# A change to a kernel

A Trainium2 kernel in raw Bass for eight cores. Each change is traced through the code before it is run; then its result is given, and at the end why.

## The inputs

From the reference program:

~~~python
kernel_name = 'mk_xattn_ffn_d1_seqx_r8_41d876'
~~~

The reference program's inputs, by name, type and shape, before any split over the cores:

~~~text
x: float32 [4, 256, 256]
ctx_1024: float32 [4, 256, 128]
L0_xattn_in_proj_w: float32 [256, 128]
L0_xattn_conv_w: float32 [256, 4]
L0_xattn_conv_b: float32 [256]
L0_xattn_x_proj_w: float32 [40, 256]
L0_xattn_dt_proj_w: float32 [256, 8]
L0_xattn_dt_proj_b: float32 [256]
L0_xattn_A_log: float32 [256, 16]
L0_xattn_D: float32 [256]
L0_ffn_wg: float32 [8, 256]
L0_ffn_gate_w: float32 [8, 256, 512]
L0_ffn_up_w: float32 [8, 256, 512]
L0_ffn_down_w: float32 [8, 512, 256]
L0_ffn_shared_gate_w: float32 [256, 512]
L0_ffn_shared_up_w: float32 [256, 512]
L0_ffn_shared_down_w: float32 [512, 256]
~~~

## The kernel

This version passes the check below. Parts that the changes do not touch are left out, as marked.

~~~python
from contextlib import ExitStack
import concourse.bass as bass
from concourse import mybir
F32 = mybir.dt.float32
F32R = mybir.dt.float32r
BF16 = mybir.dt.bfloat16
ALU = mybir.AluOpType
ACT = mybir.ActivationFunctionType
AX_X = mybir.AxisListType.X
P = 128
CORES = 8
B = 4
L = 256
OWN = 128
WIN = 2 * OWN
DM = 128
H = 256
KH = H // P
NS = 16
DR = 8
DC = 4
I = 512
IC = I // P
E = 8
EPS = 1e-5
BC = 2 * NS
SHARED = E
NG = 4
GROUPS = NS // NG
UNITS = [(k, g) for k in range(KH) for g in range(GROUPS)]
BLOCKS = WIN // P
KINDS = 3
GATE, UP, DOWN = range(KINDS)
TAP_ORDER = [(0, 1), (0, 2), (1, 1), (0, 3), (1, 2), (1, 3)]
MAT = KH * I
EXPERTS = [SHARED] + list(range(E))
STEPS = len(EXPERTS)
RAW = 8
SPLIT = 8
PLAIN_DOWNS = (1, 3, 5, 7)
RING = 3
FIRST_MATS = 3
assert IC * H == MAT and WIN == L and BLOCKS == 2
def use_order():
    order = []
    for i in range(STEPS + 2):
        if i < STEPS:
            order += [(i, GATE), (i, UP)]
        if i >= 2:
            order.append((i - 2, DOWN))
    return order
ORDER = use_order()
MATS = len(ORDER)
PLACE = {m: n for n, m in enumerate(ORDER)}
WHOLE = [PLACE[0, GATE], PLACE[0, UP]]
PLAIN = {PLACE[i, DOWN]: n for n, i in enumerate(PLAIN_DOWNS)}
SPLITS = [n for n in range(MATS) if n not in WHOLE and n not in PLAIN]
TURN = {n: j for j, n in enumerate(SPLITS)}
def highs_by(i):
    return min(len(SPLITS), SPLIT + sum(n <= PLACE[i, UP] + (i >= 2) for n in SPLITS))
def lows_of_hid(i):
    return sum(d not in PLAIN_DOWNS for d in range(i + 1))
HI_IN_UNIT = [1, 0, 1, 0, 0, 0, 1, 0]
C_CTX = 0
C_INW = C_CTX + DC - 1 + WIN
C_TAPS = C_INW + H
C_CONVB = C_TAPS + KH * DC
C_FIRST = C_CONVB + KH
C_XPW = C_FIRST
C_IDENT = C_XPW + KH * BC
C_LIVE = C_IDENT + P
C_ALOG = C_LIVE + 1
C_D = C_ALOG + KH * NS
C_RANK = C_D + KH
C_WG = C_RANK + E
C_END = C_WG + KH * E
T_DT, T_X, T_BIAS, T_END = range(0, 4 * H, H)
def build(nc, xz, xo, params, dt_w, weights, c_wire, out):
    with ExitStack() as stack:
        def sb(name, shape, dt=F32):
            return stack.enter_context(nc.sbuf_tensor(name, shape, dt))
        def sem(name):
            return stack.enter_context(nc.semaphore(name))
        par = sb("par", [P, C_END])
        dtw = sb("dtw", [DR, T_END])
        xz_sb = sb("xz_sb", [P, KH, H])
        xo_sb = sb("xo_sb", [P, H])
# ... lines 88 to 95 left out
        xp_w = par[:, C_XPW:C_IDENT].rearrange("p (k c) -> p k c", k=KH)
        ident = par[:, C_IDENT:C_LIVE]
        live = par[:, C_LIVE:C_ALOG]
        a_log = par[:, C_ALOG:C_D]
# ... lines 100 to 102 left out
        filler = sb("filler", [P, I], BF16)
        eps = sb("eps", [P, 1])
        ones_row = sb("ones_row", [1, P])
        live_half = sb("live_half", [P, 1])
        a_neg = sb("a_neg", [P, KH * NS])
        d_half = sb("d_half", [P, KH])
        diag_d = sb("diag_d", [P, KH, P])
        conv = sb("conv", [P, KH, WIN])
        tanh_u = sb("tanh_u", [P, KH, WIN])
        u2 = sb("u2", [P, KH, WIN])
        step_map = sb("step_map", [P, KH, H])
        c_rows = sb("c_rows", [NS, OWN])
        c_all = sb("c_all", [P, NS, OWN])
        b_t = sb("b_t", [P, BLOCKS, NS])
# ... lines 117 to 126 left out
        stats = sb("stats", [P, 2 * KH, 6])
        mv = sb("mv", [P, KH + 1, 2])
        neg_half_v = sb("neg_half_v", [P, KH + 1])
        lnv = sb("lnv", [P, KH + 1])
        rstd = sb("rstd", [P, KH + 1])
        nr = sb("nr", [P, KH + 1])
        root = sb("root", [P, KH + 1])
        half_root = sb("half_root", [P, KH])
        shift = sb("shift", [P, KH])
        whole_shift = sb("whole_shift", [P, KH])
        neg_mean = sb("neg_mean", [P, KH])
        z = sb("z", [P, KH, OWN])
        gate2 = sb("gate2", [P, KH, OWN])
        gate_t = sb("gate_t", [P, H])
        tanh_z = sb("tanh_z", [P, KH, OWN])
        xo_sum = sb("xo_sum", [P, 1])
        y_sum = sb("y_sum", [P, KH])
        sum0 = sb("sum0", [P, 1])
        mean = sb("mean", [P, 1])
        half_scale = sb("half_scale", [P, 1])
        x1 = sb("x1", [P, H])
        xc = sb("xc", [P, H])
        xc_t = sb("xc_t", [P, KH, P])
        xc_hi = sb("xc_hi", [P, KH, P], F32R)
        xc_lo = sb("xc_lo", [P, KH, P], F32R)
# ... lines 152 to 154 left out
        both = sb("both", [P, E])
        wts = sb("wts", [P, E + 1])
        def flat(buf, i):
            return buf[:, :, :].rearrange("p n t -> p (n t)")[:, i * I:(i + 1) * I]
# ... lines 159 to 165 left out
        ps_drive = [stack.enter_context(nc.psum_tensor(f"drives{i}", [P, 2 * I], F32)) for i in range(2)]
        bank = [ps_drive[i // 2][:, i % 2 * I:(i % 2 + 1) * I] for i in range(4)]
        bank += [stack.enter_context(nc.psum_tensor(f"bank{i}", [P, I], F32))[:, :] for i in range(4, 8)]
        ps_conv = bank[0:2]
        ps_xdbl = bank[0]
        ps_map = bank[2].rearrange("p (k c) -> p k c", k=KH)
        ps_ut = [bank[at][:, from_col:from_col + BLOCKS * P].rearrange("p (b c) -> p b c", b=BLOCKS)
                 for at, from_col in ((1, 0), (5, H))]
        ps_gt = bank[5][:, H:]
        ps_filler = bank[3]
        ps_step = [bank[at][:, 0:BLOCKS * P].rearrange("p (b c) -> p b c", b=BLOCKS) for at in (4, 7)]
        ps_c = bank[4]
        ps_y = [bank[5], bank[6]]
        ps_bt = bank[6][:, H:H + BLOCKS * NS]
        ps_delta = bank[6:8]
        ps_xct = bank[2:4]
        ps_logits = bank[3][:, 0:E]
# ... lines 183 to 190 left out
        par_in, par2_in, dtw_in = sem("par_in"), sem("par2_in"), sem("dtw_in")
# ... lines 192 to 196 left out
        whole_in = [sem(f"whole_in{m}") for m in (GATE, UP)]
        out_stored = sem("out_stored")
        filler_set, eps_set, ones_set, zeros_set = sem("filler_set"), sem("eps_set"), sem("ones_set"), sem("zeros_set")
        live_done, map_made, map_done = sem("live_done"), sem("map_made"), sem("map_done")
        a_exp_done, a_neg_done = sem("a_exp_done"), sem("a_neg_done")
        d_half_done, diag_d_done = sem("d_half_done"), sem("diag_d_done")
        xin_done, tap0_done = sem("xin_done"), sem("tap0_done")
        taps_done = [sem(f"taps_done{k}") for k in range(KH)]
        tanh_u_done, u_done = sem("tanh_u_done"), sem("u_done")
        xdbl_done, bt_done, ut_done = sem("xdbl_done"), sem("bt_done"), sem("ut_done")
        c_rows_done, c_copied = sem("c_rows_done"), sem("c_copied")
        b_t_done, half_diag_done, diag_b_done = sem("b_t_done"), sem("half_diag_done"), sem("diag_b_done")
        dtp_done, abs_done, exp_done, step_w_done, ln_done = sem("dtp_done"), sem("abs_done"), sem("exp_done"), sem("step_w_done"), sem("ln_done")
        q_done, t_done, delta_done, du_done, turned_done = sem("q_done"), sem("t_done"), sem("delta_done"), sem("du_done"), sem("turned_done")
# ... lines 211 to 213 left out
        zstats_link, zmv_done, zn_link, z_done = sem("zstats_link"), sem("zmv_done"), sem("zn_link"), sem("z_done")
        vneg_done, shift_done, tanh_z_done, gate2_done = sem("vneg_done"), sem("shift_done"), sem("tanh_z_done"), sem("gate2_done")
        root_done, lnv_done, rstd_done = sem("root_done"), sem("lnv_done"), sem("rstd_done")
        gt_done, gate_t_done = sem("gt_done"), sem("gate_t_done")
        xo_sum_done, gated_y_done, sum0_done, mean_done = sem("xo_sum_done"), sem("gated_y_done"), sem("sum0_done"), sem("mean_done")
        xc_done, xc_stats_done, mv_done, var_done = sem("xc_done"), sem("xc_stats_done"), sem("mv_done"), sem("var_done")
        xct_done, xc_hi_done, xc_lo_done, xc_t_done, x1_done = sem("xct_done"), sem("xc_hi_done"), sem("xc_lo_done"), sem("xc_t_done"), sem("x1_done")
        post_link, half_scale_done = sem("post_link"), sem("half_scale_done")
        logits_done, shifted_done, prob_done = sem("logits_done"), sem("shifted_done"), sem("prob_done")
# ... lines 223 to 230 left out
        def _(sp):
            sp.dma_start(par[:, 0:C_FIRST], params[:, 0:C_FIRST]).then_inc(par_in, 16)
            sp.dma_start(dtw[:, :], dt_w).then_inc(dtw_in, 16)
            sp.dma_start(par[:, C_FIRST:], params[:, C_FIRST:]).then_inc(par2_in, 16)
            sp.dma_start(xo_sb[:, :], xo).then_inc(xo_in, 16)
            sp.dma_start(xz_sb[:, :, :], xz.rearrange("(k p) h -> p k h", p=P)).then_inc(xz_in, 16)
            for n, (i, m) in enumerate(ORDER):
                if n == FIRST_MATS:
                    sp.wait_ge(c_rows_done, 1)
                    sp.dma_start(c_wire, c_rows[:, :]).then_inc(c_sent, 16)
                    sp.wait_ge(c_sent, 16)
# ... lines 242 to 259 left out
        def _(pe):
            def keep_warm(count, bank_of=ps_filler, cols=I):
                for _ in range(count):
                    nc.tensor.matmul(bank_of[:, 0:cols], filler[:, 0:P], filler[:, 0:cols], start=True, stop=True)
            pe.wait_ge(filler_set, 1)
            keep_warm(8)
            pe.wait_ge(par_in, 16)
            for k in range(KH):
                nc.tensor.matmul(ps_conv[k][:, 0:DC - 1 + WIN], in_w[:, k * P:(k + 1) * P], ctx,
# ... lines 269 to 276 left out
                for b in range(BLOCKS):
                    nc.tensor.matmul(ps_step[k][:, b, :], ones_row[:, :], dtw[0:1, T_BIAS + k * P:T_BIAS + (k + 1) * P],
                                     start=(b == 0), stop=False, skip_group_check=True)
            for k, j in TAP_ORDER:
                pe.wait_ge(taps_done[k], j)
                keep_warm(2, cols=3 * P)
            def turn_u(k):
                for b in range(BLOCKS):
                    mm = nc.tensor.transpose(ps_ut[k][:, b, :], u2[:, k, b * P:(b + 1) * P], ident)
                mm.then_inc(ut_done, 1)
            def add_step(k, half):
                for b in range(BLOCKS):
                    mm = nc.tensor.matmul(ps_step[k][:, b, :], u2[:, half, b * P:(b + 1) * P], step_map[:, half, k * P:(k + 1) * P],
                                          start=False, stop=(half == KH - 1), skip_group_check=True)
                return mm
            pe.wait_ge(map_done, 1)
            pe.wait_ge(u_done, 1)
            add_step(0, 0)
            add_step(1, 0)
            pe.wait_ge(u_done, KH)
            add_step(0, 1).then_inc(dtp_done, 1)
            pe.wait_ge(par2_in, 16)
            for b in range(BLOCKS):
                for k in range(KH):
                    mm = nc.tensor.matmul(ps_bt[:, b * NS:(b + 1) * NS], u2[:, k, b * P:(b + 1) * P], xp_w[:, k, NS:],
                                          start=(b == 0 and k == 0), stop=(k == KH - 1), skip_group_check=True)
            mm.then_inc(bt_done, 1)
            add_step(1, 1).then_inc(dtp_done, 1)
            for k in range(KH):
                mm = nc.tensor.matmul(ps_xdbl[0:NS, 0:OWN], xp_w[:, k, 0:NS], u2[:, k, OWN:], start=(k == 0), stop=(k == KH - 1))
            mm.then_inc(xdbl_done, 1)
            turn_u(0)
            turn_u(1)
            keep_warm(2)
            for step in (exp_done, q_done, t_done):
                pe.wait_ge(step, 1)
                keep_warm(2)
            def turn_delta(k):
                pe.wait_ge(delta_done, k + 1)
                pe.wait_ge(b_t_done, 1)
                for b in range(BLOCKS):
                    mm = nc.tensor.transpose(ps_delta[k][:, b * P:(b + 1) * P], delta_t[:, k, b, :], ident)
                mm.then_inc(turned_done, 1)
# ... lines 320 to 335 left out
            def skip(k):
                nc.tensor.matmul(ps_y[k][:, 0:P], u2[:, k, OWN:], diag_d[:, k, :], start=True, stop=False,
                                 skip_group_check=True)
            def add_states(u):
                k, g = UNITS[u]
                pe.wait_ge(*((part_done, u + 1) if u < len(UNITS) - 1 else (last_part_done, 1)))
                for n in range(NG):
                    mm = nc.tensor.matmul(ps_y[k][:, 0:P], part[u % 2][:, n, :], ident, start=False,
                                          stop=(g == GROUPS - 1 and n == NG - 1), is_transpose=True, skip_group_check=True)
                mm.then_inc(y_done, 1)
# ... lines 346 to 370 left out
            pe.wait_ge(scan_done, len(UNITS))
            keep_warm(3)
            add_states(len(UNITS) - 1)
            keep_warm(1)
            pe.wait_ge(gated_y_done, KH)
            keep_warm(2)
            for k in range(KH):
                pe.wait_ge(xc_done, k + 1)
                nc.tensor.transpose(ps_xct[k][:, 0:P], xc[:, k * P:(k + 1) * P], ident).then_inc(xct_done, 1)
            def logits():
                pe.wait_ge(xc_t_done, KH)
                for k in range(KH):
                    mm = nc.tensor.matmul(ps_logits, xc_t[:, k, :], wg[:, k, :], start=(k == 0), stop=(k == KH - 1))
                mm.then_inc(logits_done, 1)
            def project_whole(m):
                pe.wait_ge(whole_in[m], 16)
                for k in range(KH):
                    pe.wait_ge(xc_t_done, k + 1)
                    mm = nc.tensor.matmul((ps_gate if m == GATE else ps_up)[0], xc_t[:, k, :], w_whole[m][:, k * I:(k + 1) * I],
                                          start=(k == 0), stop=(k == KH - 1))
                mm.then_inc(mat_used, 1)
            def project(i, m):
# ... lines 393 to 396 left out
                if i >= 2:
                    pe.wait_ge(*((gated_done, i - 1) if m == GATE else (hid_done, i - 1)))
                elif m == UP:
                    pe.wait_ge(x1_done, 1)
                todo = [(x, w, k) for x, w in [(xc_hi, w_hi), (xc_lo, w_hi), (xc_hi, w_lo)] for k in range(KH)]
                for t, (x, w, k) in enumerate(todo):
                    if i == 1 and m == GATE and w is w_hi:
# ... lines 404 to 420 left out
            def down_plain(i):
                pe.wait_ge(down_in[PLAIN_DOWNS.index(i)], 16)
                pe.wait_ge(hid_hi_done, i + 1)
                for c in range(IC):
                    mm = nc.tensor.matmul(ps_out, hid_hi[i % 2][:, c, :].bitcast(F32),
                                          w_down[PLAIN_DOWNS.index(i)][:, c * H:(c + 1) * H],
                                          start=False, stop=False, skip_group_check=True)
                mm.then_inc(mat_used, 1)
# ... lines 429 to 462 left out
        def _(act):
            def split_hi(j):
                act.wait_ge(w_in[j % RAW], 16 * (j // RAW + 1))
                if j >= SPLIT:
                    act.wait_ge(mat_used, SPLITS[j - SPLIT] + 1)
                nc.scalar.copy(w_hi[j % SPLIT][:, :], w_raw[j % RAW][:, :]).then_inc(w_hi_done, 1)
            def variance_log(at):
                nc.scalar.activation(lnv[:, at], mv[:, at, 1], ACT.Ln, bias=eps[:, :]).then_inc(lnv_done, 1)
            def inverse_root(at, count):
                act.wait_ge(lnv_done, count)
                nc.scalar.activation(rstd[:, at], lnv[:, at], ACT.Exp, scale=-0.5).then_inc(rstd_done, 1)
            def tables(name):
                act.preload_act_table_set(name)
# ... lines 476 to 479 left out
                nc.scalar.activation(conv[:, k, :], ps_conv[k][:, 0:WIN], ACT.Identity, bias=conv_b[:, k:k + 1],
                                     scale=taps[:, k, 0:1]).then_inc(tap0_done, 1)
            act.wait_ge(map_made, 1)
            nc.scalar.mul(step_map[:, :, :], ps_map, 0.5).then_inc(map_done, 1)
            for k in range(KH):
                act.wait_ge(taps_done[k], DC - 1)
                nc.scalar.activation(tanh_u[:, k, :], conv[:, k, :], ACT.Tanh, scale=0.5).then_inc(tanh_u_done, 1)
                if k == 0:
                    act.wait_ge(xo_in, 16)
                    nc.scalar.activation(result[:, :], xo_sb[:, :], ACT.Identity, accum_out=xo_sum[:, :]).then_inc(xo_sum_done, 1)
            tables("natural_log_exp_and_others")
            act.wait_ge(par2_in, 16)
            nc.scalar.activation(a_neg[:, :], a_log, ACT.Exp).then_inc(a_exp_done, 1)
            def step_size(k):
                act.wait_ge(dtp_done, k + 1)
                nc.scalar.activation(step_abs[:, k, :, :], ps_step[k], ACT.Abs).then_inc(abs_done, 1)
            def step_exp(k):
                act.wait_ge(abs_done, k + 1)
                nc.scalar.activation(step_e[:, k, :, :], step_abs[:, k, :, :], ACT.Exp, scale=-1.0).then_inc(exp_done, 1)
            def step_1e(k):
                act.wait_ge(exp_done, k + 1)
                nc.scalar.activation(step_w[:, k, :, :], step_e[:, k, :, :], ACT.Identity, bias=1.0).then_inc(step_w_done, 1)
            def step_log(k):
                act.wait_ge(exp_done, k + 1)
                nc.scalar.activation(step_ln[:, k, :, :], step_e[:, k, :, :], ACT.Ln, bias=1.0).then_inc(ln_done, 1)
# ... lines 505 to 525 left out
            for u, (k, g) in enumerate(UNITS):
# ... lines 527 to 533 left out
                    act.wait_ge(zmv_done, 1)
                    variance_log(slice(0, KH))
                    inverse_root(slice(0, KH), 1)
                if u == 2:
                    tables("exp_and_others")
                if u == GROUPS:
                    act.wait_ge(shift_done, 2)
                    act.wait_ge(xz_in, 16)
                    for half in range(KH):
                        nc.scalar.activation(tanh_z[:, half, :], xz_sb[:, half, 0:OWN], ACT.Tanh, bias=shift[:, half:half + 1],
                                             scale=half_root[:, half:half + 1]).then_inc(tanh_z_done, 1)
                    for half in range(KH):
                        nc.scalar.activation(z[:, half, :], xz_sb[:, half, 0:OWN], ACT.Identity, bias=whole_shift[:, half:half + 1],
                                             scale=root[:, half:half + 1]).then_inc(z_done, 1)
                if u == len(UNITS) - 2:
                    act.wait_ge(gt_done, 1)
                    nc.scalar.mul(gate_t[:, :], ps_gt, 0.5).then_inc(gate_t_done, 1)
            act.wait_ge(c_in[GROUPS - 1], 16)
            nc.scalar.copy(ps_c, c_all[:, NS - NG:, :].rearrange("p n t -> p (n t)")).then_inc(c_copied, 1)
            tables("natural_log_exp_and_others")
            while split < SPLIT:
                split_hi(split)
                split += 1
            for k in range(KH):
# ... lines 558 to 588 left out
        def _(pool):
# ... lines 590 to 592 left out
                ins = nc.gpsimd.memset(decay[i][:, :, 0:1], 0.0)
            ins.then_inc(zeros_set, 1)
            pool.wait_ge(par2_in, 16)
            nc.gpsimd.tensor_scalar(live_half[:, :], live, 0.5, None, ALU.mult).then_inc(live_done, 1)
            nc.gpsimd.tensor_scalar(d_half[:, :], d_skip, 0.5, None, ALU.mult).then_inc(d_half_done, 1)
            pool.wait_ge(d_half_done, 1)
            nc.gpsimd.tensor_tensor(diag_d[:, :, :], ident.unsqueeze(1).to_broadcast([P, KH, P]),
# ... lines 600 to 602 left out
            def z_root():
# ... lines 604 to 611 left out
                pool.wait_ge(zn_link, 3)
                nc.gpsimd.tensor_tensor(r, c, y, ALU.mult).then_inc(root_done, 1)
                pool.wait_ge(root_done, 1)
                nc.gpsimd.tensor_scalar(half_root[:, :], r, 0.5, None, ALU.mult).then_inc(zn_link, 1)
                pool.wait_ge(zn_link, 4)
                nc.gpsimd.tensor_tensor(shift[:, :], neg_mean[:, :], half_root[:, :], ALU.mult).then_inc(shift_done, 1)
                nc.gpsimd.tensor_tensor(whole_shift[:, :], neg_mean[:, :], r, ALU.mult).then_inc(shift_done, 1)
            def b_diagonals(first, some):
                for b in range(BLOCKS):
                    ins = nc.gpsimd.tensor_tensor(diag_b[:, b, first:first + some, :],
                                                  ident.unsqueeze(1).to_broadcast([P, some, P]),
                                                  b_t[:, b, first:first + some].unsqueeze(2).to_broadcast([P, some, P]), ALU.mult)
                return ins
            def split_lo(j, cols=MAT, at=0):
                nc_cols = slice(at, at + cols)
                pool.wait_ge(w_hi_done, j + 1)
                return nc.gpsimd.tensor_tensor(w_lo[j % SPLIT][:, nc_cols], w_raw[j % RAW][:, nc_cols],
                                               w_hi[j % SPLIT][:, nc_cols].bitcast(F32), ALU.subtract)
            def parts(u):
                k, g = UNITS[u]
                pool.wait_ge(c_in[g], 16)
                pool.wait_ge(scan_done, u + 1)
                if u >= 2:
                    pool.wait_ge(y_done, u - 1)
                nc.gpsimd.tensor_tensor(part[u % 2][:, :, :], state[u % RING][:, :, OWN:],
                                        c_all[:, g * NG:(g + 1) * NG, :], ALU.mult).then_inc(part_done, 1)
            def gate_of_z():
                pool.wait_ge(z_done, KH)
                pool.wait_ge(tanh_z_done, KH)
                nc.gpsimd.tensor_tensor(gate2[:, :, :], tanh_z[:, :, :], z[:, :, :], ALU.mult).then_inc(gate2_done, 1)
            pool.wait_ge(b_t_done, 1)
            b_diagonals(0, NG // 2).then_inc(half_diag_done, 1)
# ... lines 644 to 660 left out
        def _(dve):
            links = {}
            def link(ins, chain):
                links[chain.name] = links.get(chain.name, 0) + 1
                ins.then_inc(chain, 1)
                dve.wait_ge(chain, links[chain.name])
# ... lines 667 to 680 left out
            for k in range(KH):
                ins = nc.vector.bn_stats(stats[:, k, :], xz_sb[:, k, :])
            ins.then_inc(zstats_link, 1)
            dve.wait_ge(bt_done, 1)
            dve.wait_ge(live_done, 1)
            nc.vector.tensor_scalar(b_t[:, 0, :], ps_bt[:, 0:NS], live_half[:, :], None, ALU.mult)
            nc.vector.tensor_scalar(b_t[:, 1, :], ps_bt[:, NS:], 0.5, None, ALU.mult).then_inc(b_t_done, 1)
            def step_sum(k):
                dve.wait_ge(exp_done, k + 1)
                nc.vector.scalar_tensor_tensor(out=ps_step[k], in0=ps_step[k], scalar=0.0,
                                               in1=step_e[:, k, :, :], op0=ALU.max, op1=ALU.add).then_inc(q_done, 1)
            def step_rest(k):
                dve.wait_ge(step_w_done, k + 1)
                dve.wait_ge(q_done, k + 1)
                nc.vector.scalar_tensor_tensor(out=ps_step[k], in0=step_w[:, k, :, :], scalar=-1.0,
                                               in1=ps_step[k], op0=ALU.add, op1=ALU.subtract).then_inc(t_done, 1)
            def step_total(k):
                dve.wait_ge(ln_done, k + 1)
                dve.wait_ge(t_done, k + 1)
                nc.vector.tensor_tensor(delta_t[:, k, :, :], step_ln[:, k, :, :], ps_step[k],
                                        ALU.subtract).then_inc(delta_done, 1)
            def step_u(k):
                dve.wait_ge(ut_done, k + 1)
                dve.wait_ge(delta_done, k + 1)
                nc.vector.scalar_tensor_tensor(out=du_t[:, k, :, :], in0=ps_ut[k], scalar=0.5,
                                               in1=delta_t[:, k, :, :], op0=ALU.mult, op1=ALU.mult).then_inc(du_done, 1)
# ... lines 707 to 714 left out
            def last_parts():
                u = len(UNITS) - 1
                dve.wait_ge(c_copied, 1)
                dve.wait_ge(scan_done, u + 1)
                dve.wait_ge(y_done, u - 1)
                nc.vector.tensor_tensor(part[u % 2][:, :, :], state[u % RING][:, :, OWN:],
                                        ps_c.rearrange("p (n t) -> p n t", n=NG), ALU.mult).then_inc(last_part_done, 1)
            def gated_y(k):
                at = slice(k * P, (k + 1) * P)
                dve.wait_ge(y_done, (k + 1) * GROUPS)
                nc.vector.scalar_tensor_tensor(out=ps_y[k][:, 0:P], in0=ps_y[k][:, 0:P], scalar=1.0, in1=gate_t[:, at],
                                               op0=ALU.mult, op1=ALU.mult, accum_out=y_sum[:, k:k + 1]).then_inc(gated_y_done, 1)
            def first_scan(half):
                some = slice(half * NG // 2, (half + 1) * NG // 2)
                dve.wait_ge(*((drive_done, 1) if half else (half_drive_done, 1)))
                dve.wait_ge(*((decay_done, 1) if half else (half_decay_done, 1)))
                ins = nc.vector.tensor_tensor_scan(state[0][:, some, :].rearrange("p n t -> p (n t)"),
                                                   decay[0][:, some, :].rearrange("p n t -> p (n t)"),
                                                   ps_drive[1][:, half * I:(half + 1) * I], 0.0, ALU.mult, ALU.add)
                if half:
                    ins.then_inc(scan_done, 1)
            step_sum(0)
            dve.wait_ge(xdbl_done, 1)
            nc.vector.tensor_scalar(c_rows[:, :], ps_xdbl[0:NS, 0:OWN], 0.5, None, ALU.mult).then_inc(c_rows_done, 1)
            step_rest(0)
            step_total(0)
            step_u(0)
# ... lines 742 to 744 left out
            for k in range(KH):
                ins = nc.vector.bn_aggr(mv[:, k, :], stats[:, k, :])
            ins.then_inc(zmv_done, 1)
            dve.wait_ge(zeros_set, 1)
            first_scan(0)
            dve.wait_ge(zmv_done, 1)
            nc.vector.tensor_scalar(neg_mean[:, :], mv[:, 0:KH, 0], -1.0, None, ALU.mult)
            nc.vector.tensor_scalar(neg_half_v[:, 0:KH], mv[:, 0:KH, 1], EPS, -0.5, ALU.add, ALU.mult).then_inc(vneg_done, 1)
            step_total(1)
            step_u(1)
            first_scan(1)
# ... lines 756 to 761 left out
                    dve.wait_ge(xo_sum_done, 1)
                    nc.vector.tensor_scalar(sum0[:, :], y_sum[:, 0:1], xo_sum[:, :], None, ALU.add).then_inc(sum0_done, 1)
            last_parts()
            gated_y(1)
            dve.wait_ge(gated_y_done, KH)
            dve.wait_ge(sum0_done, 1)
            nc.vector.tensor_scalar(mean[:, :], y_sum[:, 1:2], sum0[:, :], 1.0 / H, ALU.add, ALU.mult).then_inc(mean_done, 1)
            dve.wait_ge(mean_done, 1)
            for k in range(KH):
                at = slice(k * P, (k + 1) * P)
                nc.vector.scalar_tensor_tensor(out=xc[:, at], in0=ps_y[k][:, 0:P], scalar=mean[:, :], in1=xo_sb[:, at],
                                               op0=ALU.subtract, op1=ALU.add).then_inc(xc_done, 1)
            for k in range(KH):
                dve.wait_ge(xc_done, k + 1)
                nc.vector.bn_stats(stats[:, KH + k, :], xc[:, k * P:(k + 1) * P]).then_inc(xc_stats_done, 1)
            dve.wait_ge(xc_stats_done, KH)
            nc.vector.bn_aggr(mv[:, KH, :], stats[:, KH:, :]).then_inc(mv_done, 1)
            dve.wait_ge(mv_done, 1)
            nc.vector.tensor_scalar(neg_half_v[:, KH:KH + 1], mv[:, KH, 1:2], EPS, -0.5, ALU.add, ALU.mult).then_inc(var_done, 1)
            for k in range(KH):
                at = slice(k * P, (k + 1) * P)
                ins = nc.vector.tensor_tensor(x1[:, at], ps_y[k][:, 0:P], xo_sb[:, at], ALU.add)
            ins.then_inc(x1_done, 1)
            y, v, c = rstd[:, KH:], neg_half_v[:, KH:], nr[:, KH:]
            dve.wait_ge(var_done, 1)
            dve.wait_ge(rstd_done, 2)
# ... lines 788 to 796 left out
            def route(ins):
                link(ins, route_link)
# ... lines 799 to 846 left out
                    nc.vector.tensor_tensor(hid_lo[(i - 1) % 2][:, :, :],
                                            ps_hid[(i - 1) % 2].rearrange("p (c t) -> p c t", c=IC),
                                            hid_hi[(i - 1) % 2][:, :, :].bitcast(F32), ALU.subtract).then_inc(hid_lo_done, 1)
            dve.wait_ge(x1_done, 1)
            dve.wait_ge(mat_used, MATS)
            nc.vector.tensor_tensor(result[:, :], ps_out, x1[:, :], ALU.add).then_inc(result_done, 1)
def kernel(x, ctx_1024, L0_xattn_in_proj_w, L0_xattn_conv_w, L0_xattn_conv_b, L0_xattn_x_proj_w,
           L0_xattn_dt_proj_w, L0_xattn_dt_proj_b, L0_xattn_A_log, L0_xattn_D, L0_ffn_wg, L0_ffn_gate_w,
           L0_ffn_up_w, L0_ffn_down_w, L0_ffn_shared_gate_w, L0_ffn_shared_up_w, L0_ffn_shared_down_w):
    import numpy as np
    import concourse.bacc as bacc
    from concourse.bass_utils import run_bass_kernel_spmd
    def halves(a):
        a = np.asarray(a).reshape(-1, P, int(np.prod(np.shape(a)[1:], dtype=int)))
        return a.transpose(1, 0, 2).reshape(P, -1)
    xp = np.concatenate([np.asarray(L0_xattn_x_proj_w)[DR + NS:].T, np.asarray(L0_xattn_x_proj_w)[DR:DR + NS].T], axis=1)
    gate = np.concatenate([np.asarray(L0_ffn_gate_w), np.asarray(L0_ffn_shared_gate_w)[None]])
    up = np.concatenate([np.asarray(L0_ffn_up_w), np.asarray(L0_ffn_shared_up_w)[None]])
    down = np.concatenate([np.asarray(L0_ffn_down_w), np.asarray(L0_ffn_shared_down_w)[None]])
    weights = np.ascontiguousarray(
        np.stack([np.stack([halves(gate[e]), halves(up[e]), halves(down[e])]) for e in range(E + 1)]))
    dt_w = np.zeros((DR, T_END), np.float32)
    dt_w[:, T_DT:T_DT + H] = np.asarray(L0_xattn_dt_proj_w).T
    dt_w[:, T_X:T_X + H] = np.asarray(L0_xattn_x_proj_w)[:DR]
    dt_w[0, T_BIAS:T_BIAS + H] = np.asarray(L0_xattn_dt_proj_b)
    x, ctx_1024 = np.asarray(x), np.asarray(ctx_1024)
    in_maps = []
    for core in range(CORES):
        batch, half = divmod(core, 2)
        own = slice(half * OWN, (half + 1) * OWN)
        other = slice((1 - half) * OWN, (2 - half) * OWN)
        window = np.zeros((DM, DC - 1 + WIN), np.float32)
        seen = ctx_1024[batch, :(half + 1) * OWN].T
        window[:, DC - 1 + WIN - seen.shape[1]:] = seen
        params = np.concatenate([
            window, np.asarray(L0_xattn_in_proj_w).T, halves(L0_xattn_conv_w), halves(L0_xattn_conv_b),
            halves(xp), np.eye(P, dtype=np.float32), np.full((P, 1), half, np.float32),
            halves(L0_xattn_A_log), halves(L0_xattn_D),
            np.tile(np.arange(E, 0, -1, dtype=np.float32), (P, 1)), halves(np.asarray(L0_ffn_wg).T)], axis=1)
        in_maps.append({
            "xz": np.ascontiguousarray(np.concatenate([x[batch][:, own], x[batch][:, other]], axis=1)),
            "xo": np.ascontiguousarray(x[batch, own]),
            "params": np.ascontiguousarray(params),
            "dt_w": dt_w,
            "weights": weights,
        })
    nc = bacc.Bacc("TRN2", target_bir_lowering=False, num_devices=CORES)
    args = [nc.dram_tensor(name, a.shape, mybir.dt.from_np(a.dtype), kind="ExternalInput").ap()
            for name, a in in_maps[0].items()]
    args.append(nc.dram_tensor("c_wire", (NS, OWN), F32, kind="Internal").ap())
    args.append(nc.dram_tensor("out", (OWN, H), F32, kind="ExternalOutput").ap())
    build(nc, *args)
    result = run_bass_kernel_spmd(nc, in_maps, core_ids=list(range(CORES)))
    return np.concatenate([result.results[core]["out"] for core in range(CORES)]).reshape(B, L, H)
~~~

## The check

Each version is built for the chip and then run in the instruction-level simulator with its race detector on. The run must end, and the outputs must be finite and agree with the reference within bounds. A version can fail by a data race, a semaphore race, a deadlock, NaN or inf, wrong values, a read of memory that it has not written, or a refusal by the build. The simulator fills memory that was never written with NaN and refuses most reads of bytes that still belong to an earlier tile. The race detector takes semaphore waits and drains, with what follows from them, as order. Queue order serves between TensorE's matmuls and transposes, except in the row-tile case below; on another engine it does not order a compute instruction's write after an earlier compute instruction's read, whatever the distance. It also counts as data races, when nothing orders them, two engines on one PSUM bank and 32-partition quadrant, reads included; two matmuls from different row tiles of one tiling mode into one bank and quadrant; and two Pool instructions in which different Q7 cores both read or both write the same 16 partitions, the cores being counted from each operand's start partition. A wait on an engine's compute instruction covers its earlier compute instructions. Most reads of SBUF or PSUM bytes last written under another tensor's name are refused, padding included.

## Change 1, to the kernel above

~~~diff
--- before.py
+++ after.py
@@ -53,14 +53,17 @@
 MATS = len(ORDER)
 PLACE = {m: n for n, m in enumerate(ORDER)}
 WHOLE = [PLACE[0, GATE], PLACE[0, UP]]
+SENT_LATE = 3
 PLAIN = {PLACE[i, DOWN]: n for n, i in enumerate(PLAIN_DOWNS)}
 SPLITS = [n for n in range(MATS) if n not in WHOLE and n not in PLAIN]
 TURN = {n: j for j, n in enumerate(SPLITS)}
+FETCH = sorted(range(MATS), key=lambda n: n + (SENT_LATE - 0.5 if n in PLAIN else 0))
 def highs_by(i):
     return min(len(SPLITS), SPLIT + sum(n <= PLACE[i, UP] + (i >= 2) for n in SPLITS))
 def lows_of_hid(i):
     return sum(d not in PLAIN_DOWNS for d in range(i + 1))
-HI_IN_UNIT = [1, 0, 1, 0, 0, 0, 1, 0]
+HI_IN_UNIT = [0, 0, 0, 1, 0, 0, 1, 0]
+HI_FIRST = 5
 C_CTX = 0
 C_INW = C_CTX + DC - 1 + WIN
 C_TAPS = C_INW + H
@@ -103,14 +106,13 @@
         filler = sb("filler", [P, I], BF16)
         eps = sb("eps", [P, 1])
         ones_row = sb("ones_row", [1, P])
-        live_half = sb("live_half", [P, 1])
         a_neg = sb("a_neg", [P, KH * NS])
         d_half = sb("d_half", [P, KH])
         diag_d = sb("diag_d", [P, KH, P])
         conv = sb("conv", [P, KH, WIN])
         tanh_u = sb("tanh_u", [P, KH, WIN])
         u2 = sb("u2", [P, KH, WIN])
-        step_map = sb("step_map", [P, KH, H])
+        step_map = sb("step_map", [P, KH, KH, P + NS])
         c_rows = sb("c_rows", [NS, OWN])
         c_all = sb("c_all", [P, NS, OWN])
         b_t = sb("b_t", [P, BLOCKS, NS])
@@ -131,9 +133,7 @@
         rstd = sb("rstd", [P, KH + 1])
         nr = sb("nr", [P, KH + 1])
         root = sb("root", [P, KH + 1])
-        half_root = sb("half_root", [P, KH])
         shift = sb("shift", [P, KH])
-        whole_shift = sb("whole_shift", [P, KH])
         neg_mean = sb("neg_mean", [P, KH])
         z = sb("z", [P, KH, OWN])
         gate2 = sb("gate2", [P, KH, OWN])
@@ -142,10 +142,9 @@
         xo_sum = sb("xo_sum", [P, 1])
         y_sum = sb("y_sum", [P, KH])
         sum0 = sb("sum0", [P, 1])
-        mean = sb("mean", [P, 1])
+        mean_down = sb("mean_down", [P, 1])
         half_scale = sb("half_scale", [P, 1])
         x1 = sb("x1", [P, H])
-        xc = sb("xc", [P, H])
         xc_t = sb("xc_t", [P, KH, P])
         xc_hi = sb("xc_hi", [P, KH, P], F32R)
         xc_lo = sb("xc_lo", [P, KH, P], F32R)
@@ -173,10 +172,11 @@
                  for at, from_col in ((1, 0), (5, H))]
         ps_gt = bank[5][:, H:]
         ps_filler = bank[3]
-        ps_step = [bank[at][:, 0:BLOCKS * P].rearrange("p (b c) -> p b c", b=BLOCKS) for at in (4, 7)]
+        ps_step_b = bank[4][:, 0:BLOCKS * (P + NS)].rearrange("p (b c) -> p b c", b=BLOCKS)
+        ps_bt = ps_step_b[:, :, P:]
+        ps_step = [ps_step_b[:, :, 0:P], bank[7][:, 0:BLOCKS * P].rearrange("p (b c) -> p b c", b=BLOCKS)]
         ps_c = bank[4]
         ps_y = [bank[5], bank[6]]
-        ps_bt = bank[6][:, H:H + BLOCKS * NS]
         ps_delta = bank[6:8]
         ps_xct = bank[2:4]
         ps_logits = bank[3][:, 0:E]
@@ -197,13 +197,13 @@
         whole_in = [sem(f"whole_in{m}") for m in (GATE, UP)]
         out_stored = sem("out_stored")
         filler_set, eps_set, ones_set, zeros_set = sem("filler_set"), sem("eps_set"), sem("ones_set"), sem("zeros_set")
-        live_done, map_made, map_done = sem("live_done"), sem("map_made"), sem("map_done")
+        b_cols_done, map_made, map_done = sem("b_cols_done"), sem("map_made"), sem("map_done")
         a_exp_done, a_neg_done = sem("a_exp_done"), sem("a_neg_done")
         d_half_done, diag_d_done = sem("d_half_done"), sem("diag_d_done")
         xin_done, tap0_done = sem("xin_done"), sem("tap0_done")
         taps_done = [sem(f"taps_done{k}") for k in range(KH)]
         tanh_u_done, u_done = sem("tanh_u_done"), sem("u_done")
-        xdbl_done, bt_done, ut_done = sem("xdbl_done"), sem("bt_done"), sem("ut_done")
+        xdbl_done, ut_done = sem("xdbl_done"), sem("ut_done")
         c_rows_done, c_copied = sem("c_rows_done"), sem("c_copied")
         b_t_done, half_diag_done, diag_b_done = sem("b_t_done"), sem("half_diag_done"), sem("diag_b_done")
         dtp_done, abs_done, exp_done, step_w_done, ln_done = sem("dtp_done"), sem("abs_done"), sem("exp_done"), sem("step_w_done"), sem("ln_done")
@@ -216,7 +216,7 @@
         root_done, lnv_done, rstd_done = sem("root_done"), sem("lnv_done"), sem("rstd_done")
         gt_done, gate_t_done = sem("gt_done"), sem("gate_t_done")
         xo_sum_done, gated_y_done, sum0_done, mean_done = sem("xo_sum_done"), sem("gated_y_done"), sem("sum0_done"), sem("mean_done")
-        xc_done, xc_stats_done, mv_done, var_done = sem("xc_done"), sem("xc_stats_done"), sem("mv_done"), sem("var_done")
+        x1_stats_done, mv_done, var_done = sem("x1_stats_done"), sem("mv_done"), sem("var_done")
         xct_done, xc_hi_done, xc_lo_done, xc_t_done, x1_done = sem("xct_done"), sem("xc_hi_done"), sem("xc_lo_done"), sem("xc_t_done"), sem("x1_done")
         post_link, half_scale_done = sem("post_link"), sem("half_scale_done")
         logits_done, shifted_done, prob_done = sem("logits_done"), sem("shifted_done"), sem("prob_done")
@@ -234,8 +234,9 @@
             sp.dma_start(par[:, C_FIRST:], params[:, C_FIRST:]).then_inc(par2_in, 16)
             sp.dma_start(xo_sb[:, :], xo).then_inc(xo_in, 16)
             sp.dma_start(xz_sb[:, :, :], xz.rearrange("(k p) h -> p k h", p=P)).then_inc(xz_in, 16)
-            for n, (i, m) in enumerate(ORDER):
-                if n == FIRST_MATS:
+            for at, n in enumerate(FETCH):
+                i, m = ORDER[n]
+                if at == FIRST_MATS:
                     sp.wait_ge(c_rows_done, 1)
                     sp.dma_start(c_wire, c_rows[:, :]).then_inc(c_sent, 16)
                     sp.wait_ge(c_sent, 16)
@@ -262,7 +263,7 @@
                 for _ in range(count):
                     nc.tensor.matmul(bank_of[:, 0:cols], filler[:, 0:P], filler[:, 0:cols], start=True, stop=True)
             pe.wait_ge(filler_set, 1)
-            keep_warm(8)
+            keep_warm(10)
             pe.wait_ge(par_in, 16)
             for k in range(KH):
                 nc.tensor.matmul(ps_conv[k][:, 0:DC - 1 + WIN], in_w[:, k * P:(k + 1) * P], ctx,
@@ -277,40 +278,33 @@
                 for b in range(BLOCKS):
                     nc.tensor.matmul(ps_step[k][:, b, :], ones_row[:, :], dtw[0:1, T_BIAS + k * P:T_BIAS + (k + 1) * P],
                                      start=(b == 0), stop=False, skip_group_check=True)
-            for k, j in TAP_ORDER:
-                pe.wait_ge(taps_done[k], j)
-                keep_warm(2, cols=3 * P)
+            for k in range(KH):
+                pe.wait_ge(taps_done[k], DC - 1)
+                keep_warm(2 - k, cols=3 * P)
             def turn_u(k):
                 for b in range(BLOCKS):
                     mm = nc.tensor.transpose(ps_ut[k][:, b, :], u2[:, k, b * P:(b + 1) * P], ident)
                 mm.then_inc(ut_done, 1)
             def add_step(k, half):
+                cols = P + NS if k == 0 else P
                 for b in range(BLOCKS):
-                    mm = nc.tensor.matmul(ps_step[k][:, b, :], u2[:, half, b * P:(b + 1) * P], step_map[:, half, k * P:(k + 1) * P],
-                                          start=False, stop=(half == KH - 1), skip_group_check=True)
+                    mm = nc.tensor.matmul((ps_step[1] if k else ps_step_b)[:, b, :], u2[:, half, b * P:(b + 1) * P],
+                                          step_map[:, half, k, 0:cols], start=False, stop=(half == KH - 1), skip_group_check=True)
                 return mm
             pe.wait_ge(map_done, 1)
+            pe.wait_ge(b_cols_done, 1)
             pe.wait_ge(u_done, 1)
             add_step(0, 0)
-            add_step(1, 0)
             pe.wait_ge(u_done, KH)
             add_step(0, 1).then_inc(dtp_done, 1)
             pe.wait_ge(par2_in, 16)
-            for b in range(BLOCKS):
-                for k in range(KH):
-                    mm = nc.tensor.matmul(ps_bt[:, b * NS:(b + 1) * NS], u2[:, k, b * P:(b + 1) * P], xp_w[:, k, NS:],
-                                          start=(b == 0 and k == 0), stop=(k == KH - 1), skip_group_check=True)
-            mm.then_inc(bt_done, 1)
-            add_step(1, 1).then_inc(dtp_done, 1)
             for k in range(KH):
                 mm = nc.tensor.matmul(ps_xdbl[0:NS, 0:OWN], xp_w[:, k, 0:NS], u2[:, k, OWN:], start=(k == 0), stop=(k == KH - 1))
             mm.then_inc(xdbl_done, 1)
+            add_step(1, 0)
+            add_step(1, 1).then_inc(dtp_done, 1)
             turn_u(0)
             turn_u(1)
-            keep_warm(2)
-            for step in (exp_done, q_done, t_done):
-                pe.wait_ge(step, 1)
-                keep_warm(2)
             def turn_delta(k):
                 pe.wait_ge(delta_done, k + 1)
                 pe.wait_ge(b_t_done, 1)
@@ -371,12 +365,21 @@
             pe.wait_ge(scan_done, len(UNITS))
             keep_warm(3)
             add_states(len(UNITS) - 1)
+            def turn_x1(k):
+                pe.wait_ge(x1_done, k + 1)
+                nc.tensor.matmul(ps_xct[k][:, 0:P], x1[:, k * P:(k + 1) * P], ident, start=True, stop=False, is_transpose=True,
+                                 skip_group_check=True)
+            def centre(k):
+                pe.wait_ge(mean_done, 1)
+                nc.tensor.matmul(ps_xct[k][:, 0:P], mean_down[:, :].to_broadcast([P, P]), ident, start=False, stop=True,
+                                 skip_group_check=True).then_inc(xct_done, 1)
+            turn_x1(0)
             keep_warm(1)
             pe.wait_ge(gated_y_done, KH)
-            keep_warm(2)
-            for k in range(KH):
-                pe.wait_ge(xc_done, k + 1)
-                nc.tensor.transpose(ps_xct[k][:, 0:P], xc[:, k * P:(k + 1) * P], ident).then_inc(xct_done, 1)
+            keep_warm(1)
+            centre(0)
+            turn_x1(1)
+            centre(1)
             def logits():
                 pe.wait_ge(xc_t_done, KH)
                 for k in range(KH):
@@ -397,7 +400,7 @@
                 if i >= 2:
                     pe.wait_ge(*((gated_done, i - 1) if m == GATE else (hid_done, i - 1)))
                 elif m == UP:
-                    pe.wait_ge(x1_done, 1)
+                    pe.wait_ge(x1_done, KH)
                 todo = [(x, w, k) for x, w in [(xc_hi, w_hi), (xc_lo, w_hi), (xc_hi, w_lo)] for k in range(KH)]
                 for t, (x, w, k) in enumerate(todo):
                     if i == 1 and m == GATE and w is w_hi:
@@ -480,7 +483,9 @@
                 nc.scalar.activation(conv[:, k, :], ps_conv[k][:, 0:WIN], ACT.Identity, bias=conv_b[:, k:k + 1],
                                      scale=taps[:, k, 0:1]).then_inc(tap0_done, 1)
             act.wait_ge(map_made, 1)
-            nc.scalar.mul(step_map[:, :, :], ps_map, 0.5).then_inc(map_done, 1)
+            nc.scalar.mul(step_map[:, :, :, 0:P], ps_map.rearrange("p h (k c) -> p h k c", k=KH), 0.5).then_inc(map_done, 1)
+            act.wait_ge(par2_in, 16)
+            nc.scalar.activation(a_neg[:, :], a_log, ACT.Exp).then_inc(a_exp_done, 1)
             for k in range(KH):
                 act.wait_ge(taps_done[k], DC - 1)
                 nc.scalar.activation(tanh_u[:, k, :], conv[:, k, :], ACT.Tanh, scale=0.5).then_inc(tanh_u_done, 1)
@@ -488,8 +493,6 @@
                     act.wait_ge(xo_in, 16)
                     nc.scalar.activation(result[:, :], xo_sb[:, :], ACT.Identity, accum_out=xo_sum[:, :]).then_inc(xo_sum_done, 1)
             tables("natural_log_exp_and_others")
-            act.wait_ge(par2_in, 16)
-            nc.scalar.activation(a_neg[:, :], a_log, ACT.Exp).then_inc(a_exp_done, 1)
             def step_size(k):
                 act.wait_ge(dtp_done, k + 1)
                 nc.scalar.activation(step_abs[:, k, :, :], ps_step[k], ACT.Abs).then_inc(abs_done, 1)
@@ -534,24 +537,23 @@
                     act.wait_ge(zmv_done, 1)
                     variance_log(slice(0, KH))
                     inverse_root(slice(0, KH), 1)
-                if u == 2:
+                if u == GROUPS - 1:
                     tables("exp_and_others")
                 if u == GROUPS:
-                    act.wait_ge(shift_done, 2)
+                    act.wait_ge(shift_done, 1)
                     act.wait_ge(xz_in, 16)
                     for half in range(KH):
-                        nc.scalar.activation(tanh_z[:, half, :], xz_sb[:, half, 0:OWN], ACT.Tanh, bias=shift[:, half:half + 1],
-                                             scale=half_root[:, half:half + 1]).then_inc(tanh_z_done, 1)
-                    for half in range(KH):
-                        nc.scalar.activation(z[:, half, :], xz_sb[:, half, 0:OWN], ACT.Identity, bias=whole_shift[:, half:half + 1],
+                        nc.scalar.activation(z[:, half, :], xz_sb[:, half, 0:OWN], ACT.Identity, bias=shift[:, half:half + 1],
                                              scale=root[:, half:half + 1]).then_inc(z_done, 1)
+                    act.wait_ge(z_done, KH)
+                    nc.scalar.activation(tanh_z[:, :, :], z[:, :, :], ACT.Tanh, scale=0.5).then_inc(tanh_z_done, 1)
                 if u == len(UNITS) - 2:
                     act.wait_ge(gt_done, 1)
                     nc.scalar.mul(gate_t[:, :], ps_gt, 0.5).then_inc(gate_t_done, 1)
             act.wait_ge(c_in[GROUPS - 1], 16)
             nc.scalar.copy(ps_c, c_all[:, NS - NG:, :].rearrange("p n t -> p (n t)")).then_inc(c_copied, 1)
             tables("natural_log_exp_and_others")
-            while split < SPLIT:
+            while split < HI_FIRST:
                 split_hi(split)
                 split += 1
             for k in range(KH):
@@ -593,7 +595,7 @@
                 ins = nc.gpsimd.memset(decay[i][:, :, 0:1], 0.0)
             ins.then_inc(zeros_set, 1)
             pool.wait_ge(par2_in, 16)
-            nc.gpsimd.tensor_scalar(live_half[:, :], live, 0.5, None, ALU.mult).then_inc(live_done, 1)
+            nc.gpsimd.tensor_scalar(step_map[:, :, 0, P:], xp_w[:, :, NS:], 0.5, None, ALU.mult).then_inc(b_cols_done, 1)
             nc.gpsimd.tensor_scalar(d_half[:, :], d_skip, 0.5, None, ALU.mult).then_inc(d_half_done, 1)
             pool.wait_ge(d_half_done, 1)
             nc.gpsimd.tensor_tensor(diag_d[:, :, :], ident.unsqueeze(1).to_broadcast([P, KH, P]),
@@ -612,10 +614,7 @@
                 pool.wait_ge(zn_link, 3)
                 nc.gpsimd.tensor_tensor(r, c, y, ALU.mult).then_inc(root_done, 1)
                 pool.wait_ge(root_done, 1)
-                nc.gpsimd.tensor_scalar(half_root[:, :], r, 0.5, None, ALU.mult).then_inc(zn_link, 1)
-                pool.wait_ge(zn_link, 4)
-                nc.gpsimd.tensor_tensor(shift[:, :], neg_mean[:, :], half_root[:, :], ALU.mult).then_inc(shift_done, 1)
-                nc.gpsimd.tensor_tensor(whole_shift[:, :], neg_mean[:, :], r, ALU.mult).then_inc(shift_done, 1)
+                nc.gpsimd.tensor_tensor(shift[:, :], neg_mean[:, :], r, ALU.mult).then_inc(shift_done, 1)
             def b_diagonals(first, some):
                 for b in range(BLOCKS):
                     ins = nc.gpsimd.tensor_tensor(diag_b[:, b, first:first + some, :],
@@ -637,7 +636,7 @@
                                         c_all[:, g * NG:(g + 1) * NG, :], ALU.mult).then_inc(part_done, 1)
             def gate_of_z():
                 pool.wait_ge(z_done, KH)
-                pool.wait_ge(tanh_z_done, KH)
+                pool.wait_ge(tanh_z_done, 1)
                 nc.gpsimd.tensor_tensor(gate2[:, :, :], tanh_z[:, :, :], z[:, :, :], ALU.mult).then_inc(gate2_done, 1)
             pool.wait_ge(b_t_done, 1)
             b_diagonals(0, NG // 2).then_inc(half_diag_done, 1)
@@ -681,10 +680,11 @@
             for k in range(KH):
                 ins = nc.vector.bn_stats(stats[:, k, :], xz_sb[:, k, :])
             ins.then_inc(zstats_link, 1)
-            dve.wait_ge(bt_done, 1)
-            dve.wait_ge(live_done, 1)
-            nc.vector.tensor_scalar(b_t[:, 0, :], ps_bt[:, 0:NS], live_half[:, :], None, ALU.mult)
-            nc.vector.tensor_scalar(b_t[:, 1, :], ps_bt[:, NS:], 0.5, None, ALU.mult).then_inc(b_t_done, 1)
+            dve.wait_ge(dtp_done, 1)
+            nc.vector.tensor_scalar(b_t[:, 0, :], ps_bt[:, 0, :], live, None, ALU.mult)
+            nc.vector.tensor_copy(b_t[:, 1, :], ps_bt[:, 1, :]).then_inc(b_t_done, 1)
+            dve.wait_ge(xdbl_done, 1)
+            nc.vector.tensor_scalar(c_rows[:, :], ps_xdbl[0:NS, 0:OWN], 0.5, None, ALU.mult).then_inc(c_rows_done, 1)
             def step_sum(k):
                 dve.wait_ge(exp_done, k + 1)
                 nc.vector.scalar_tensor_tensor(out=ps_step[k], in0=ps_step[k], scalar=0.0,
@@ -734,8 +734,6 @@
                 if half:
                     ins.then_inc(scan_done, 1)
             step_sum(0)
-            dve.wait_ge(xdbl_done, 1)
-            nc.vector.tensor_scalar(c_rows[:, :], ps_xdbl[0:NS, 0:OWN], 0.5, None, ALU.mult).then_inc(c_rows_done, 1)
             step_rest(0)
             step_total(0)
             step_u(0)
@@ -745,11 +743,13 @@
             for k in range(KH):
                 ins = nc.vector.bn_aggr(mv[:, k, :], stats[:, k, :])
             ins.then_inc(zmv_done, 1)
+            dve.wait_ge(zmv_done, 1)
+            for k in range(KH):
+                nc.vector.tensor_scalar(neg_mean[:, k:k + 1], mv[:, k, 0:1], -1.0, None, ALU.mult)
+                ins = nc.vector.tensor_scalar(neg_half_v[:, k:k + 1], mv[:, k, 1:2], EPS, -0.5, ALU.add, ALU.mult)
+            ins.then_inc(vneg_done, 1)
             dve.wait_ge(zeros_set, 1)
             first_scan(0)
-            dve.wait_ge(zmv_done, 1)
-            nc.vector.tensor_scalar(neg_mean[:, :], mv[:, 0:KH, 0], -1.0, None, ALU.mult)
-            nc.vector.tensor_scalar(neg_half_v[:, 0:KH], mv[:, 0:KH, 1], EPS, -0.5, ALU.add, ALU.mult).then_inc(vneg_done, 1)
             step_total(1)
             step_u(1)
             first_scan(1)
@@ -762,26 +762,25 @@
                     dve.wait_ge(xo_sum_done, 1)
                     nc.vector.tensor_scalar(sum0[:, :], y_sum[:, 0:1], xo_sum[:, :], None, ALU.add).then_inc(sum0_done, 1)
             last_parts()
+            def x1_half(k):
+                at = slice(k * P, (k + 1) * P)
+                dve.wait_ge(gated_y_done, k + 1)
+                nc.vector.tensor_tensor(x1[:, at], ps_y[k][:, 0:P], xo_sb[:, at], ALU.add).then_inc(x1_done, 1)
+            def x1_stats(k):
+                dve.wait_ge(x1_done, k + 1)
+                nc.vector.bn_stats(stats[:, KH + k, :], x1[:, k * P:(k + 1) * P]).then_inc(x1_stats_done, 1)
+            x1_half(0)
+            x1_stats(0)
             gated_y(1)
             dve.wait_ge(gated_y_done, KH)
             dve.wait_ge(sum0_done, 1)
-            nc.vector.tensor_scalar(mean[:, :], y_sum[:, 1:2], sum0[:, :], 1.0 / H, ALU.add, ALU.mult).then_inc(mean_done, 1)
-            dve.wait_ge(mean_done, 1)
-            for k in range(KH):
-                at = slice(k * P, (k + 1) * P)
-                nc.vector.scalar_tensor_tensor(out=xc[:, at], in0=ps_y[k][:, 0:P], scalar=mean[:, :], in1=xo_sb[:, at],
-                                               op0=ALU.subtract, op1=ALU.add).then_inc(xc_done, 1)
-            for k in range(KH):
-                dve.wait_ge(xc_done, k + 1)
-                nc.vector.bn_stats(stats[:, KH + k, :], xc[:, k * P:(k + 1) * P]).then_inc(xc_stats_done, 1)
-            dve.wait_ge(xc_stats_done, KH)
+            nc.vector.tensor_scalar(mean_down[:, :], y_sum[:, 1:2], sum0[:, :], -1.0 / H, ALU.add, ALU.mult).then_inc(mean_done, 1)
+            x1_half(1)
+            x1_stats(1)
+            dve.wait_ge(x1_stats_done, KH)
             nc.vector.bn_aggr(mv[:, KH, :], stats[:, KH:, :]).then_inc(mv_done, 1)
             dve.wait_ge(mv_done, 1)
             nc.vector.tensor_scalar(neg_half_v[:, KH:KH + 1], mv[:, KH, 1:2], EPS, -0.5, ALU.add, ALU.mult).then_inc(var_done, 1)
-            for k in range(KH):
-                at = slice(k * P, (k + 1) * P)
-                ins = nc.vector.tensor_tensor(x1[:, at], ps_y[k][:, 0:P], xo_sb[:, at], ALU.add)
-            ins.then_inc(x1_done, 1)
             y, v, c = rstd[:, KH:], neg_half_v[:, KH:], nr[:, KH:]
             dve.wait_ge(var_done, 1)
             dve.wait_ge(rstd_done, 2)
@@ -847,7 +846,7 @@
                     nc.vector.tensor_tensor(hid_lo[(i - 1) % 2][:, :, :],
                                             ps_hid[(i - 1) % 2].rearrange("p (c t) -> p c t", c=IC),
                                             hid_hi[(i - 1) % 2][:, :, :].bitcast(F32), ALU.subtract).then_inc(hid_lo_done, 1)
-            dve.wait_ge(x1_done, 1)
+            dve.wait_ge(x1_done, KH)
             dve.wait_ge(mat_used, MATS)
             nc.vector.tensor_tensor(result[:, :], ps_out, x1[:, :], ALU.add).then_inc(result_done, 1)
 def kernel(x, ctx_1024, L0_xattn_in_proj_w, L0_xattn_conv_w, L0_xattn_conv_b, L0_xattn_x_proj_w,
~~~

### Trace

1. Hunks in order.
- Constants: `FETCH` reorders weight loads; `HI_IN_UNIT` changes; `HI_FIRST` is 5.
- Buffers: `live_half`, `half_root`, `whole_shift`, `xc` go. `mean` becomes `mean_down`. `step_map` becomes [P, 2, 2, 144].
- PSUM: `ps_bt` moves from bank 6 into bank 4, columns 128..143 of each 144-column block. `ps_step[0]` takes columns 0..127 of each block.
- Semaphores: `live_done`, `bt_done`, `xc_done`, `xc_stats_done` go; `b_cols_done`, `x1_stats_done` come.
- SP: the loop walks `FETCH`.
- PE: fillers change, the B product rides on `add_step(0, *)`, three filler waits go, and `x1` is transposed and then centred by a matmul.
- ACT: strided map write, earlier `a_neg`, z before tanh, one `tanh_z_done`.
- Pool: writes the B columns of `step_map`; one `shift`.
- DVE: `b_t` is read after `dtp_done`; `c_rows` is earlier; `neg_mean` goes by halves; `x1` replaces `xc`.

2. FETCH. ORDER places are (0,G)0, (0,U)1, (1,G)2, (1,U)3, (2,G)4, (2,U)5, (0,D)6, (3,G)7, (3,U)8, (1,D)9, and so on to (7,D)25, (8,D)26. Plain downs get key n+2.5: 9 goes after 11, and 25 (key 27.5) goes after 26. All 27 occur once, and the first three are still 0, 1, 2. A moved load passes only two successors, whose raw slots mostly depend on earlier splits. The slot waits themselves are in lines left out. No cycle shows.

3. HI_FIRST. Two highs go in units, then the loop runs up to 5. The remaining highs are issued in lines left out. `highs_by(i)` is at least 8, and those lines are not guessed at.

4. step_map writers. Is each read byte written under this name? ACT writes `step_map[:, :, :, 0:P]` from `ps_map.rearrange("p h (k c) -> p h k c")`, shapes [P,2,2,128] on both sides. Pool writes `step_map[:, :, 0, P:]`, [P,2,16], from `xp_w[:, :, NS:]`, SBUF to SBUF. PE reads `0:cols` with cols 144 for k=0 and 128 for k=1. The tail of k=1 is unwritten and unread. `map_done` and `b_cols_done` are both awaited before `add_step(0, 0)`.

5. Accumulation bits in bank 4. The bias matmul b=0 has `start=True`. It clears bits over the whole bank on all four quadrants, as the Trainium skill's PSUM page states of `first_mm`. Bias b=1 overwrites columns 144..271. Then `add_step(0, 0)` writes 144 columns per block without start: 0..127 add to the bias, and 128..143 find clear bits and overwrite. `add_step(0, 1)` adds to both. The B product holds the 0.5 from Pool, so `b_t` times `live`, or a plain copy, equals the old value.

6. Who reads bank 4 after `add_step(0, 1).then_inc(dtp_done, 1)`? DVE: `dve.wait_ge(dtp_done, 1)`, then `b_t[:, 0, :]` from `ps_bt[:, 0, :]` and the copy of `ps_bt[:, 1, :]`. ACT, in `step_size(0)`: `act.wait_ge(dtp_done, k + 1)`, which is 1, then Abs of `ps_step[0]`. Both lie in bank 4, partitions 0..127, so all four quadrants are shared.

7. Does anything order these two reads? From ACT to DVE, the first printed edge is `dve.wait_ge(exp_done, k + 1)` in `step_sum(0)`, which DVE issues after both `b_t` reads and after `c_rows`. From DVE to ACT, an edge would need ACT to wait on `b_t_done` or later before `step_size(0)`. The printed function waits only on `dtp_done`. Its call is in lines left out, which this diff does not alter. They were written when `ps_bt` was in bank 6, where no such wait was needed. Earlier ACT waits (`taps_done`, `xo_in`, `par2_in`) concern events that precede the B reads. So both engines are released by the same increment. The PSUM page says two engines on one bank and quadrant collide even when both read, and at disjoint columns. The check counts this as a data race.

8. Did the old code have this? `ps_bt` was `bank[6]` after `bt_done`, apart from ACT's bank 4, and `step_sum(0)` reached bank 4 only behind `exp_done`. The pair is new.

9. Removed PE waits on `exp_done`, `q_done`, `t_done`. `turn_delta(k)` still waits `delta_done`, which follows `t_done` and `ln_done` for the same k, so bank 7 is written only after `ps_step[1]` is consumed. Bank 6 no longer holds `ps_bt`. `add_step(1, 0)` and `add_step(1, 1)` write bank 7 and leave bank 4 alone.

10. c_rows. `xdbl_done` comes from PE without waiting on DVE, so the earlier DVE wait cannot lock. It reads bank 0 while PE runs `add_step(1, *)` into bank 7 and then turns u into banks 1 and 5.

11. z path. ACT writes z twice, waits `z_done` 2, and applies tanh with scale 0.5. Pool waits `z_done` 2 and `tanh_z_done` 1, which one instruction delivers. `shift = neg_mean * r` matches the Identity form, and `shift_done` reaches 1. The `z_root` lines are partly left out.

12. x1 path. `x1_half(0)` waits `gated_y_done` 1 and reads bank 5 while PE adds states in bank 6. `turn_x1(0)` starts bank 2 after all scans. Its filler is in bank 3. `centre(0)` computes the sum over p of mean_down[p]·ident[p, n], which is −mean[n] on each row, added to x1 transposed: the centred value. `mean_down` is an SBUF operand with step 0 in the free dimension; the Trainium skill does not say that this is refused. Bank 3 gets `turn_x1(1)` after the last filler, then `centre(1)`. `xct_done` totals 2.

13. Variance of `x1` equals variance of the centred value. The `x1_stats_done` wait of 2 covers both records. `x1_done` is now counted to KH at both printed waits.

14. Weighing. The values and counts traced hold. The met fault is the unordered pair in bank 4: ACT's Abs of `ps_step[0]` and DVE's reads of `ps_bt`, both behind `dtp_done` 1. Only an unseen wait could close it, and no printed line suggests one. The forecast is a data race, a PSUM bank conflict.

Verdict before the run: it fails with a data race (chance of passing: 10 in 100).

### Result

The version failed with a data race.

~~~text
PsumBankConflict: PSUM bank conflict (core 0): Activation READ(bank4) and the earlier DVE READ(bank4) both use PSUM bank 4, partitions 0-31, and nothing orders them: the earlier instruction is DVE instruction #13 and engine Activation is only synchronized with DVE instructions through #9.
Prior Instruction I-971 : DVE TensorCopy out=[dt.float32@b_t_set+16:[[32, 128], [1, 16]]] in=[dt.float32@bank4_set+272:[[512, 128], [1, 16]]]  update:S[b_t_done]++1
Current Instruction I-640 : ACT Activation wait:S[dtp_done]>=1 out=[dt.float32@step_abs_set:[[512, 128], [1, 256]]] in=[dt.float32@bank4_set:[[512, 128], [144, 2], [1, 128]], 0, 1, 0] func=ActivationFunctionType.Abs  update:S[abs_done]++1
~~~

## Trying a fix

Steps 6 and 7 found this. DVE instruction #13 is the copy of `ps_bt[:, 1, :]`, incrementing `b_t_done`; I-640 is Abs on `ps_step[0]`, gated only by `dtp_done`. `step_size` needs a wait on `b_t_done`, which covers the preceding `live` multiply too and keeps the moved columns.

~~~diff
--- before.py
+++ after.py
@@ -496,4 +496,5 @@
             def step_size(k):
                 act.wait_ge(dtp_done, k + 1)
+                act.wait_ge(b_t_done, 1)
                 nc.scalar.activation(step_abs[:, k, :, :], ps_step[k], ACT.Abs).then_inc(abs_done, 1)
             def step_exp(k):
~~~

The Abs now follows both DVE reads of bank 4, and `step_sum(0)` still follows the Abs through `exp_done`. DVE reaches `b_t_done` on `dtp_done` 1 and earlier work, none of it behind the Abs, so no cycle shows. The total of `b_t_done` stays 1. The remaining risk is a fault that the first one hid, in the split schedule, whose lines are partly left out, or in the transposed `x1` path. Chance of passing: 80 in 100.

The patched version passed the check.

The run confirms that the wait on `b_t_done` orders the pair and that the check finds no second fault; the patched version was not run on a chip. The patch cures the fault and keeps the new column layout. It gives up the overlap of the first Abs with the `b_t` reads, which had to go. A wait on `abs_done` before those reads would order them the other way. The forecast's "none of it behind the Abs" rested partly on left-out DVE lines; the passing run bears it out.

## Why change 1 failed

The deciding rule, in the check's text and the Trainium skill's PSUM page, is that two engines on one bank and quadrant conflict even when both read, at disjoint columns too. Before the change `ps_bt` lay in bank 6, and DVE's first printed access to bank 4 stood behind `exp_done`.

A chip would be exposed too: that page measured ScalarE read against VectorE read raising `PSUM_COLLISION` with mostly wrong data, if the accesses overlap. This kernel's overlap on a chip was not run.

The trace in hindsight. The forecast was right, by the real cause. Steps 6 and 7 decided it. Step 7 rested on the left-out call of `step_size(0)`; the message settles that doubt, since it says that ACT is synchronized with DVE only through #9.

Step 13 is false in "at both printed waits": four waits on `x1_done` are printed, two for KH (in `project` and before the final add) and two for k + 1 (in `turn_x1` and `x1_stats`).

Step 2's "passes only two successors" holds for the loads of places 9, 15 and 21; the load of place 25 passes only one, place 26.

Step 10's "without waiting on DVE" is not supported: PE waits for `taps_done` and `u_done` before it computes `ps_xdbl`, and the instructions that raise these are in lines left out.

Steps 2, 3 and 11 left partly unseen lines open; the patched version keeps all of those lines and passes, so they bring no fault that the check finds.

To carry over. When a PSUM view moves into a bank that another engine reads, list every engine's accesses to that bank, starting with those released by the same increment. Between accesses of two different engines to a shared quadrant, reads included, require an order through waits on completion or drains, directly or through a chain over other engines.
